# A change to a kernel

A Trainium2 kernel in raw Bass. Each change is traced through the code before it is run; then its result is given, and at the end why.

## The inputs

The reference program's inputs, by name, type and shape:

~~~text
x: float32 [4, 512, 512]
ctx_512: float32 [4, 512, 128]
L0_xattn_W0: float32 [8, 128, 64]
L0_xattn_a_self0: float32 [8, 64]
L0_xattn_a_neigh0: float32 [8, 64]
L0_xattn_b0: float32 [8, 64]
L0_xattn_W1: float32 [8, 512, 64]
L0_xattn_a_self1: float32 [8, 64]
L0_xattn_a_neigh1: float32 [8, 64]
L0_xattn_b1: float32 [8, 64]
L0_ffn_gate_w: float32 [16, 512]
L0_ffn_expert_up_w: float32 [16, 704, 512]
L0_ffn_expert_down_w: float32 [16, 512, 352]
L0_ffn_shared_up_w: float32 [1408, 512]
L0_ffn_shared_down_w: float32 [512, 704]
~~~

## The kernel

This version passes the check below. Parts that the changes do not touch are left out, as marked.

~~~python
import concourse.bass as bass
from concourse import mybir
from contextlib import ExitStack
def gat_then_experts(nc, x, ctxT, W0, as0, an0, b0, W1, as1, an1, b1, gateT, experts, out):
    f32 = mybir.dt.float32
    ALU = mybir.AluOpType
    ACT = mybir.ActivationFunctionType
    AX = mybir.AxisListType
    i32 = mybir.dt.int32
    f32r = mybir.dt.float32r
    G, N, D = x.shape
    P = 128
    NC = N // P
    H, F_IN, O = W0.shape
    KC = D // P
    TT = G * NC
    R = H * NC
# ... lines 18 to 21 left out
    HP = H // 2
    AHEAD_X = 6
    AHEAD_E = 4
    FREE = 2
    T = G * N
    E = gateT.shape[1]
    NGR, TOPG, TOPK = 4, 2, 4
    EG = E // NGR
    U = experts.shape[0]
    SH = U - E
    WL = experts.shape[2]
    DC = 3
    I = (WL - DC * D) // (2 * KC)
    LASTD = I - (DC - 1) * P
    SS = SH * TT
    RS = T * TOPK // P + E - 1
    PADS = P
    UP = KC * 2 * I
    PIECES = ((0, UP // 2), (UP // 2, UP), (UP, WL))
    NP_ = len(PIECES)
    x_v = x.rearrange("g (c p) d -> p (g c) d", p=P)
    ctx = ExitStack()
    with ctx:
        def sb(name, shape, dt=f32):
            return ctx.enter_context(nc.sbuf_tensor(name, shape, dt))
        def pb(name, shape, dt=f32):
            return ctx.enter_context(nc.psum_tensor(name, shape, dt))
        def sem(name):
            return ctx.enter_context(nc.semaphore(name))
        x_sb = sb("x_sb", [P, TT, D])
# ... lines 52 to 61 left out
        w1_sb = shared_space(KC * H * O).rearrange("p (k h o) -> p k h o", k=KC, h=H)
        att_bc = sb("att_bc", [P, 4, H * O])
        b_col = sb("b_col", [P, 2, HP])
        b_neg = sb("b_neg", [P, 2, HP])
        prod = sb("prod", [P, H * O])
        wa = sb("wa", [P, 1 + KC, 2 * H])
        ident = sb("ident", [P, P])
# ... lines 69 to 74 left out
        hT = shared_space(KC * N).rearrange("p (c n) -> p c n", c=KC)
# ... lines 76 to 78 left out
        t_sb = sb("t_sb", [P, 2, N])
# ... lines 80 to 94 left out
        gate_sb = sb("gate_sb", [P, KC, E])
        xg = sb("xg", [P, 2, D])
# ... lines 97 to 99 left out
        xT_hi = sb("xT_hi", [P, 2, KC, P], f32r)
        xT = [a[:].rearrange("p (k q) -> p k q", k=KC) for a in (pos, neg)]
        xT_lo = sb("xT_lo", [P, 2, KC, P], f32r)
# ... lines 103 to 116 left out
        first = sb("first", [P, E])
# ... lines 118 to 134 left out
        owner = sb("owner", [1, RS, E])
        prior = sb("prior", [1, RS])
        ctl = sb("ctl", [1, 3, RS], i32)
        ctl_f = sb("ctl_f", [1, 3, RS])
        gidx = sb("gidx", [P, 2], i32)
        sidx = sb("sidx", [P, 2], i32)
        sg = sb("sg", [P, I])
        hid = sb("hid", [P, I])
        hidT_hi = sb("hidT_hi", [P, DC, P], f32r)
        hidT_lo = sb("hidT_lo", [P, DC, P], f32r)
        up_sb = prod[:, 0:I]
# ... lines 146 to 151 stand in the diff
        BEFORE_COUNTS = TT // 2 - 1 - TT // 4
        tr_ps = pb("tr_ps", [P, 2, NC, P])
        o_ps = pb("o_ps", [P, 2, N])
        f_ps = pb("f_ps", [P, NC, H * O])
        def hidden_ps(a, b):
            return f_ps[:, 0, a * P:b * P].rearrange("p (c q) -> p c q", q=P)
        w_in = sem("w_in")
        x_in = [sem(f"x_in{g}") for g in range(G)]
        ctx_in = sem("ctx_in")
        t_out = sem("t_out")
        t_in = [sem(f"t_in{i}") for i in range(2)]
# ... lines 163 to 184 left out
        evac_done = sem("evac_done")
        mixed = sem("mixed")
        parts_ready = sem("parts_ready")
        elu_parts = sem("elu_parts")
        hT_ready = sem("hT_ready")
        h_turned = sem("h_turned")
        x2_ready = sem("x2_ready")
        stored = sem("stored")
        moe_set = sem("moe_set")
        moe_consts = sem("moe_consts")
        MC = 7
# ... lines 196 to 202 stand in the diff
        gate_in = sem("gate_in")
        turned = sem("turned")
        xT_ready = sem("xT_ready")
        xT_split = sem("xT_split")
        logits_done = sem("logits_done")
        route_step = sem("route_step")
        shift_done = sem("shift_done")
        exp_done = sem("exp_done")
        sel_ready = sem("sel_ready")
        counted = sem("counted")
        entry_ready = sem("entry_ready")
# ... lines 214 to 230 left out
        sp_waited, pool_waited, dve_waited, pe_waited = [sem(f"{n}_waited") for n in ("sp", "pool", "dve", "pe")]
        block = ctx.enter_context(nc.Block())
        @block.sync
        def _(sp):
            sp.dma_start(w0_sb[:, 0, :, :], W0.rearrange("h f o -> f h o")).then_inc(w_in, 16)
            for n, a in enumerate((as0, an0, as1, an1)):
                sp.dma_start(att_bc[:, n, :], a.rearrange("h o -> (h o)").partition_broadcast(P)).then_inc(w_in, 16)
            for k in range(KC):
                sp.dma_start(w1_sb[:, k, :, :], W1[:, k * P:(k + 1) * P, :].rearrange("h f o -> f h o")).then_inc(w_in, 16)
            for n, a in enumerate((b0, b1)):
                sp.dma_start(b_col[:, n, :], a.rearrange("(j i) o -> (i o) j", i=2),
                             allow_slow_non_contiguous=True).then_inc(w_in, 16)
            for g in range(G):
                sp.dma_start(x_sb[:, NC * g:NC * (g + 1), :], x_v[:, NC * g:NC * (g + 1), :]).then_inc(x_in[g], 16)
            for u in range(SH):
                if u:
                    sp.wait_ge(raw_in, 16 * u)
                sp.dma_start(w_stage[:, u * WL:(u + 1) * WL], experts[E + u, :, :]).then_inc(raw_in, 16)
            def load_context(g):
                sp.dma_start(ctx_sb[:], ctxT[bass.ds(g, 1), :, :].rearrange("a f n -> f (a n)")).then_inc(ctx_in, 16)
            def rows_out(L, l):
                sp.wait_ge(st_copied, L + 1)
                sp.dma_start(t_rows[l], st_sb[H:2 * H, :]).then_inc(t_out, 16)
                sp.wait_ge(t_out, 16 * L + 16)
            def row_in(L, l, h, i):
                if not (isinstance(L, int) and L == 0 and isinstance(h, int)):
                    sp.wait_ge(x_ready, R * L + NC * (h - 1))
                sp.dma_start(t_sb[:, i, :], t_rows[l, bass.ds(h, 1), :].rearrange("a n -> (a n)").partition_broadcast(P)).then_inc(t_in[i], 16)
            def graph(g, last=False):
                for l in range(2):
                    L = 2 * g + l
                    if l == 1:
# ... lines 263 to 265 left out
                        if not last:
                            sp.wait_ge(feat_done, L)
                            load_context(g + 1)
                    with sp.Fori(1, HP) as j:
# ... lines 270 to 272 left out
                    rows_out(L + 1, 0)
                    for i in range(2):
                        row_in(L + 1, 0, i, i)
            load_context(0)
            rows_out(0, 0)
            for i in range(2):
                row_in(0, 0, i, i)
            with sp.Fori(0, G - 1) as g:
                graph(g)
            graph(G - 1, last=True)
            sp.dma_start(gate_sb[:], gateT.rearrange("(k p) e -> p k e", p=P)).then_inc(gate_in, 16)
# ... lines 284 to 295 stand in the diff
            def load_expert(e, i, n):
                sp.wait_ge(raw_in, 16 * n)
                sp.sem_inc(sp_waited, 1)
                sp.wait_ge(lo_ready, NP_ * (n - 1))
                sp.dma_start(w_stage[:, i * WL:(i + 1) * WL],
                             experts[bass.ds(e, 1), :, :].rearrange("a p w -> p (a w)")).then_inc(raw_in, 16)
            load_tile(0, 0)
            load_tile(1, 1)
            for e in range(2):
                load_expert(e, e, SH + e)
            def store_tile(t, i):
                sp.wait_ge(y_ready, t + 1)
                sp.dma_start(out[bass.ds(t * P, P), :], y_sb[:, i, :]).then_inc(tile_out[i], 16)
            with sp.Fori(0, TT // 2 - 1) as j:
                for i in range(2):
                    sp.wait_ge(turned, TT + 2 * j + i + 1 + FREE)
                    load_tile(2 * j + i + 2, i)
                    store_tile(2 * j + i, i)
            for i in range(2):
                store_tile(TT - 2 + i, i)
            with sp.Fori(1, E // 2) as j:
                for i in range(2):
                    load_expert(2 * j + i, i, SH + 2 * j + i)
        @block.gpsimd
        def _(pool):
            nc.gpsimd.memset(ident[:], 0.0).then_inc(setup_pool, 1)
            pool.wait_ge(setup_pool, 1)
            nc.gpsimd.affine_select(out=ident[:], in_=ident[:], compare_op=ALU.not_equal, fill=1.0,
                                    base=0, pattern=[[-1, P]], channel_multiplier=1).then_inc(consts, 1)
            pool.sem_inc(T_done, RING)
            pool.sem_inc(parts_ready, FREE)
            pool.sem_inc(hT_ready, 1)
            nc.gpsimd.memset(ones[:], 1.0).then_inc(moe_set, 1)
            nc.gpsimd.memset(below[:], 1.0).then_inc(moe_set, 1)
            nc.gpsimd.memset(zrow[:], 0.0).then_inc(moe_consts, 1)
            pool.wait_ge(moe_set, 2)
            nc.gpsimd.affine_select(out=tri[:], in_=ones[:], compare_op=ALU.is_gt, fill=0.0, base=0,
                                    pattern=[[1, P]], channel_multiplier=-1).then_inc(moe_consts, 1)
            nc.gpsimd.affine_select(out=below[:], in_=below[:], compare_op=ALU.is_gt, fill=0.0, base=0,
                                    pattern=[[1, E], [-1, E]], channel_multiplier=0).then_inc(moe_consts, 1)
            exact = dict(allow_small_or_imprecise_dtypes=True)
            nc.gpsimd.iota(count[:], pattern=[[1, P]], base=0, channel_multiplier=0, **exact).then_inc(moe_consts, 1)
            nc.gpsimd.iota(count_p[:], pattern=[[P, E]], base=0, channel_multiplier=0, **exact).then_inc(moe_consts, 1)
            nc.gpsimd.iota(token[:], pattern=[[P, TT]], base=0, channel_multiplier=1, **exact).then_inc(moe_consts, 1)
            nc.gpsimd.iota(pad_row[:], pattern=[[1, 1]], base=T, channel_multiplier=1, **exact).then_inc(moe_consts, 1)
# ... lines 341 to 347 stand in the diff
                i, slot = (s // NC) % 2, s % RING
                if c == 0:
                    pool.wait_ge(t_in[i], 16 * (HP * L + j + s // RING + 1))
                    pool.wait_ge(scol_ready, H * L + h + 1)
                pool.wait_ge(T_done, R * L + RING * j + s + 1)
                pool.sem_inc(pool_waited, 1)
                nc.gpsimd.tensor_scalar(ring[:, slot, :], t_sb[:, i, :], scol[:, i, c:c + 1], 1.0,
                                        ALU.add, ALU.mult).then_inc(x_ready, 1)
            def head_pair(L, j, last):
                for s in range(RING):
                    if not (last and s + AHEAD_X >= RING):
                        sum_step(L, j, s + AHEAD_X)
                    if s % 2 == 0:
                        pool.wait_ge(rec_ready, R // 2 * L + HP * j + s // 2 + 1)
                        pool.sem_inc(pool_waited, 1)
                    nc.gpsimd.tensor_scalar(ring[:, s, :], ring[:, s, :], rec[:, s:s + 1], 1.0,
                                            ALU.mult, ALU.mult).then_inc(alpha_ready, 1)
            with pool.Fori(0, G) as g:
                for l in range(2):
# ... lines 367 to 369 left out
                    with pool.Fori(0, HP - 1) as j:
                        head_pair(L, j, False)
                    head_pair(L, HP - 1, True)
            pool.wait_ge(x2_ready, G * HP)
# ... lines 374 to 382 left out
            def shared_x_low(t, i):
                pool.wait_ge(xT_ready, TT + t + 1)
# ... lines 385 to 390 left out
            def shared_add(t, i, nth):
                pool.wait_ge(sum_copied, t + 1)
                pool.wait_ge(tile_out[i], 16 * nth + 16)
                pool.sem_inc(pool_waited, 1)
                nc.gpsimd.tensor_tensor(y_sb[:, i, :], sum_sb[:], x_sb[:, bass.ds(t, 1), :].rearrange("p a d -> p (a d)"),
                                        ALU.add).then_inc(y_ready, 1)
            def shared_tile(t, i, nth, first=False):
                shared_gate(2 * t)
                shared_hidden_low(2 * t)
                if not first:
                    shared_add(t - 1, 1 - i, nth)
                shared_gate(2 * t + 1)
                shared_x_low(t + 1, 1 - i)
                shared_hidden_low(2 * t + 1)
            def gather(r, i, copies):
                pool.wait_ge(turned, 2 * TT + r - 1 + FREE)
                nc.gpsimd.tensor_copy(gidx[:, i:i + 1], idx_tab[:, bass.ds(r, 1)]).then_inc(idx_copied, 1)
                pool.wait_ge(idx_copied, copies)
                pool.sem_inc(pool_waited, 1)
                nc.gpsimd.indirect_dma_start(xg[:, i, :], None, xn_rows, bass.IndirectOffsetOnAxis(ap=gidx[:, i:i + 1], axis=0),
                                             bounds_check=T + PADS - 1, oob_is_err=True).then_inc(xg_in[i], 16)
            def scatter(r, i, copies, first=False):
                nc.gpsimd.tensor_copy(sidx[:, i:i + 1], idx_tab[:, bass.ds(r, 1)]).then_inc(idx_copied, 1)
                if not first:
                    pool.wait_ge(added, 16 * r)
                pool.wait_ge(idx_copied, copies)
                pool.wait_ge(y_ready, TT + r + 1)
                pool.sem_inc(pool_waited, 1)
                nc.gpsimd.indirect_dma_start(out, bass.IndirectOffsetOnAxis(ap=sidx[:, i:i + 1], axis=0), y_sb[:, i, :], None,
                                             bounds_check=T + PADS - 1, oob_is_err=True, compute_op=ALU.add).then_inc(added, 16)
            shared_x_low(0, 0)
            shared_tile(0, 0, 0, first=True)
            with pool.Fori(0, TT // 2 - 1) as j:
# ... lines 424 to 441 left out
            with pool.Fori(1, (RS - 5) // 2) as j:
# ... lines 443 to 452 left out
        def _(act):
# ... lines 454 to 460 left out
            def elu_parts_step(L, l, j, i):
                half = slice(O * i, O * i + O)
                act.wait_ge(mixed, H * L + 2 * j + i + 1)
                if i == 0:
                    act.wait_ge(hT_ready, HP * L + j + 1)
                nc.scalar.activation(pos[half, :], o_ps[half, i, :], ACT.Relu, bias=b_col[half, l, bass.ds(j, 1)])
                nc.scalar.activation(neg[half, :], o_ps[half, i, :], ACT.Relu, scale=-1.0,
                                     bias=b_neg[half, l, bass.ds(j, 1)]).then_inc(parts_ready, 1)
                if i == 1:
                    act.wait_ge(parts_ready, H * L + 2 * j + 2 + FREE)
                    nc.scalar.activation(neg[:], neg[:], ACT.Exp, scale=-1.0).then_inc(elu_parts, 1)
            def head_pair(L, l, j, first, last):
                for s in range(RING):
                    r = RING * j + s
                    act.wait_ge(T_done, R * L + r + 1 + RING)
                    c = s % NC
                    nc.scalar.activation(eT[:, s // NC, :, c * P:(c + 1) * P], tr_ps[:, s % 2, :, :], ACT.Copy).then_inc(evac_done, 1)
                    if c == 0 and not first:
                        elu_parts_step(L, l, j - 1, s // NC)
                    if not (last and s + AHEAD_E >= RING):
                        exp_step(L, r + AHEAD_E, (s + AHEAD_E) % RING)
            def graph(g, last=False):
                for l in range(2):
# ... lines 484 to 487 left out
                    head_pair(L, l, 0, True, False)
                    with act.Fori(1, HP - 1) as j:
                        head_pair(L, l, j, False, False)
                    head_pair(L, l, HP - 1, False, True)
                    elu_parts_step(L, l, HP - 1, 0)
                    if l == 1 and not last:
                        exp_step(L + 1, 0, 0)
                        exp_step(L + 1, 1, 1)
                    elu_parts_step(L, l, HP - 1, 1)
                if not last:
                    exp_step(L + 1, 2, 2)
                    exp_step(L + 1, 3, 3)
            for s in range(AHEAD_E):
                exp_step(0, s, s)
            with act.Fori(0, G - 1) as g:
                graph(g)
            graph(G - 1, last=True)
            act.wait_ge(var2_done, 1)
            nc.scalar.activation(rstd[:], rstd[:], ACT.Sqrt).then_inc(std2_done, 1)
            def copy_turned(n, i):
                act.wait_ge(turned, n + 1 + FREE)
                nc.scalar.activation(xT[i], tr_ps[:, i, :, :], ACT.Copy).then_inc(xT_ready, 1)
            for u in range(SH):
                act.wait_ge(raw_in, 16 * (u + 1))
                for a, b in PIECES:
                    nc.scalar.activation(split[:, 2 * u * WL + a:2 * u * WL + b], w_stage[:, u * WL + a:u * WL + b], ACT.Copy).then_inc(hi_ready, 1)
                with act.Fori(0, TT // 4) as j:
                    for i in range(2):
                        copy_turned(u * (TT // 2) + 2 * j + i, i)
            act.wait_ge(shift_done, 1)
            nc.scalar.activation(score[:], score[:], ACT.Exp).then_inc(exp_done, 1)
            def split_high(i, p):
                a, b = PIECES[p]
                nc.scalar.activation(split[:, bass.ds(i * 2 * WL + a, b - a)], w_stage[:, bass.ds(i * WL + a, b - a)], ACT.Copy).then_inc(hi_ready, 1)
            def silu(s):
                act.wait_ge(up_done, s + 1)
                nc.scalar.activation(sg[:], o_ps[:, 0, 0:I], ACT.Silu).then_inc(silu_done, 1)
            def x_high(n, i):
                act.wait_ge(turned, TT + n + 1 + FREE)
                nc.scalar.activation(xT_hi[:, i, :, :], tr_ps[:, i, :, :], ACT.Copy).then_inc(xT_ready, 1)
            def hidden_high(s):
                act.wait_ge(hid_turned, s + 1)
                nc.scalar.activation(hidT_hi[:, 0:DC - 1, :], hidden_ps(0, DC - 1), ACT.Copy)
                nc.scalar.activation(hidT_hi[0:LASTD, DC - 1, :], f_ps[0:LASTD, 0, (DC - 1) * P:DC * P], ACT.Copy).then_inc(hidT_ready, 1)
            def shared_silu(s):
                act.wait_ge(up_done, s + 1)
                nc.scalar.activation(sg[:], o_ps[:, 0, 0:I], ACT.Silu)
                nc.scalar.activation(up_sb, o_ps[:, 1, 0:I], ACT.Copy).then_inc(silu_done, 1)
            def shared_x(t, i):
                act.wait_ge(turned, TT + t + 1 + FREE)
                nc.scalar.activation(xT_sb, tr_ps[:, i, :, :], ACT.Copy)
                nc.scalar.activation(xT_hi[:, i, :, :], tr_ps[:, i, :, :], ACT.Copy).then_inc(xT_ready, 1)
            def shared_hidden(s):
                act.wait_ge(hid_turned, s + 1)
                for out_, in_ in ((hidT, hidden_ps), (hidT_hi, hidden_ps)):
                    nc.scalar.activation(out_[:, 0:DC - 1, :], in_(0, DC - 1), ACT.Copy)
                    last = nc.scalar.activation(out_[0:LASTD, DC - 1, :], in_(DC - 1, DC)[0:LASTD].rearrange("p c q -> p (c q)"), ACT.Copy)
                last.then_inc(hidT_ready, 1)
            def shared_sum(t, first=False):
                act.wait_ge(down_done, SH * (t + 1))
                if not first:
                    act.wait_ge(y_ready, t)
                nc.scalar.activation(sum_sb[:], f_ps[:, 2, :], ACT.Copy).then_inc(sum_copied, 1)
            def shared_tile(t, i, first=False):
# ... lines 552 to 562 left out
            with act.Fori(1, TT // 2 - 1) as j:
# ... lines 564 to 576 left out
            def slot(r, i, last=False):
# ... lines 578 to 581 left out
                new = act.value_load(ctl[0:1, 2, bass.ds(r, 1)], min_val=0, max_val=1)
                with act.If(new):
                    expert = act.value_load(ctl[0:1, 0, bass.ds(r, 1)], min_val=0, max_val=E - 1)
# ... lines 585 to 597 left out
            with act.Fori(0, (RS - 1) // 2) as j:
# ... lines 599 to 602 left out
        def _(dve):
# ... lines 604 to 608 left out
            dve.wait_ge(w_in, 16 * (1 + KC + 6))
# ... lines 610 to 618 left out
            for t in range(TT):
                if t % NC == 0:
                    dve.wait_ge(x_in[t // NC], 16)
                last = nc.vector.bn_stats(stats[:, t, :], x_sb[:, t, :])
# ... lines 623 to 629 left out
            def score_step(L, j, k):
# ... lines 631 to 634 left out
                dve.wait_ge(z_ready, R // 2 * L + HP * j + k + 1)
                dve.sem_inc(dve_waited, 1)
# ... lines 637 to 640 left out
                        accum_out=mx[:, s + m:s + m + 1]).then_inc(e_ready, 1)
            def reciprocal_step(L, j, k):
                s = (2 * k) % RING
                dve.wait_ge(p_ready, R * L + RING * j + 2 * k + 2)
                nc.vector.reciprocal(rec[:, s:s + 2], rsum[:, s:s + 2]).then_inc(rec_ready, 1)
            def column_step(l, h, i):
                nc.vector.tensor_copy(scol[:, i, :], negs[:, l, :, bass.ds(h, 1)].rearrange("p c a -> p (c a)")).then_inc(scol_ready, 1)
            def weight_step(L, l, h, i):
                dve.wait_ge(parts_ready, H * L + h - 1 + FREE)
                nc.vector.tensor_copy(head_feat[:, i, :, :], feats[l][:, :, bass.ds(O * h, O)]).then_inc(head_feat_ready, 1)
            def elu_step(L, j):
# ... lines 652 to 673 stand in the diff
                if before:
                    dve.wait_ge(e_ready, R * 2 * g)
                for c in range(NC):
                    t = NC * g + c
                    nc.vector.tensor_scalar(nmask[:, c, :], x_sb[:, bass.ds(t, 1), :].rearrange("p a d -> p (a d)"),
                                            mv[:, bass.ds(t, 1), 0:1].rearrange("p a d -> p (a d)"),
                                            rstd[:, bass.ds(t, 1)], ALU.subtract, ALU.mult).then_inc(mask_step, 1)
                for c in range(NC):
                    dve.wait_ge(mask_step, 2 * NC * g + c + 1)
                    nc.vector.tensor_scalar(nmask[:, c, :], nmask[:, c, :], -1.0, -MASK, ALU.add, ALU.mult).then_inc(mask_step, 1)
            def copy_terms(L, before):
# ... lines 685 to 687 left out
                nc.vector.tensor_copy(st_sb[:], f_ps[0:2 * H, 3, :]).then_inc(st_copied, 1)
            def copy_columns(L, l):
                dve.wait_ge(s_turned, L + 1)
                nc.vector.tensor_copy(negs[:, l, :, :], f_ps[:, 2, 0:NC * 2 * H].rearrange("p (c h) -> p c h", c=NC)[:, :, 0:H]).then_inc(s_copied, 1)
                dve.wait_ge(s_copied, L + 1)
                for i in range(2):
                    column_step(l, i, i)
            def copy_features(L, l):
                dve.wait_ge(feat_done, L + 1)
                nc.vector.tensor_copy(feats[l][:], f_ps[:]).then_inc(feat_copied, 1)
                dve.wait_ge(feat_copied, L + 1)
            def add_residual(g):
                for j in range(HP):
                    dve.wait_ge(h_turned, HP * g + j + 1)
                    xt = x_sb[:, bass.ds(NC * g, NC), j * P:(j + 1) * P]
# ... lines 703 to 711 stand in the diff
                L = 2 * g + 1
# ... lines 713 to 719 stand in the diff
                    copy_terms(L + 1, True)
                head_pair(L, 1, HP - 1, False, True)
                weight_step(L, 1, H - 1, 1)
                if not last:
                    copy_columns(L + 1, 0)
# ... lines 725 to 737 stand in the diff
            graph(G - 1, last=True)
            add_residual(G - 1)
            steps = [0]
            def step(ins):
                steps[0] += 1
                ins.then_inc(route_step, 1)
                return steps[0]
            def after(n):
                dve.wait_ge(route_step, n)
            def wide(ap, n):
                return ap.unsqueeze(len(ap.shape)).to_broadcast(list(ap.shape) + [n])
            dve.wait_ge(x2_ready, G * HP)
            for t in range(TT):
                n = step(nc.vector.bn_stats(stats[:, t, :], x_sb[:, t, :]))
            after(n)
            for t in range(TT):
                n = step(nc.vector.bn_aggr(mv[:, t, :], stats[:, t, :]))
            after(n)
# ... lines 756 to 767 stand in the diff
            dve.wait_ge(logits_done, TT)
            logits = f_ps[:, 3, 0:TT * E].rearrange("p (t e) -> p t e", e=E)
            after(step(nc.vector.tensor_reduce(out=rmax[:], in_=logits, op=ALU.max, axis=AX.X)))
            nc.vector.tensor_tensor(score[:], logits, wide(rmax[:], E), ALU.subtract).then_inc(shift_done, 1)
            dve.wait_ge(exp_done, 1)
            after(step(nc.vector.tensor_reduce(out=rtot[:], in_=score[:], op=ALU.add, axis=AX.X)))
            after(step(nc.vector.reciprocal(rtot[:], rtot[:])))
            after(step(nc.vector.tensor_tensor(score[:], score[:], wide(rtot[:], E), ALU.mult)))
            def ranks(out_, in_, scratch, n):
                last = step(nc.vector.memset(out_, 0.0))
                for f in range(n):
# ... lines 779 to 799 left out
            after(step(nc.vector.tensor_copy(load[:], f_ps[:, 1, 0:E])))
# ... lines 801 to 806 left out
            after(step(nc.vector.tensor_tensor(place[:], f_ps[:, 3, 0:TT * E].rearrange("p (t e) -> p t e", e=E),
# ... lines 808 to 843 left out
            after(step(nc.vector.tensor_scalar(idx_f[:], f_ps[:, 1, 0:RS], pad_row[:, 0:1], None, ALU.add)))
            step(nc.vector.tensor_copy(w_tab[:], f_ps[:, 1, RS:2 * RS]))
# ... lines 846 to 848 left out
            def split_low(i, p, count_before):
                a, b = PIECES[p]
                dve.wait_ge(hi_ready, count_before + p + 1)
                nc.vector.tensor_tensor(split[:, bass.ds((i * 2 + 1) * WL + a, b - a)], w_stage[:, bass.ds(i * WL + a, b - a)],
                                        split[:, bass.ds(i * 2 * WL + a, b - a)].bitcast(f32), ALU.subtract).then_inc(lo_ready, 1)
# ... lines 854 to 856 left out
            def x_low(r, i):
                dve.wait_ge(xT_ready, 2 * TT + r + 1)
                nc.vector.tensor_tensor(xT_lo[:, i, :, :], tr_ps[:, i, :, :], xT_hi[:, i, :, :].bitcast(f32), ALU.subtract).then_inc(xT_split, 1)
            def hidden_low(r):
                dve.wait_ge(hidT_ready, SS + r + 1)
                nc.vector.tensor_tensor(hidT_lo[:, 0:DC - 1, :], hidden_ps(0, DC - 1), hidT_hi[:, 0:DC - 1, :].bitcast(f32), ALU.subtract)
                nc.vector.tensor_tensor(hidT_lo[0:LASTD, DC - 1, :], f_ps[0:LASTD, 0, (DC - 1) * P:DC * P],
                                        hidT_hi[0:LASTD, DC - 1, :].bitcast(f32), ALU.subtract).then_inc(hidT_split, 1)
            def weigh(r, i, first=False):
# ... lines 866 to 870 left out
                nc.vector.tensor_scalar(y_sb[:, i, :], f_ps[:, 2, :], w_tab[:, bass.ds(r, 1)], None, ALU.mult).then_inc(y_ready, 1)
            def shared_add_last():
                dve.wait_ge(down_done, SS)
                dve.wait_ge(tile_out[1], 16 * (TT // 2))
                nc.vector.tensor_tensor(y_sb[:, 1, :], f_ps[:, 2, :], x_sb[:, TT - 1, :], ALU.add).then_inc(y_ready, 1)
            def slot(r, i, first=False, last=False):
# ... lines 877 to 886 left out
                new = dve.value_load(ctl[0:1, 2, bass.ds(r, 1)], min_val=0, max_val=1)
                with dve.If(new):
                    expert = dve.value_load(ctl[0:1, 0, bass.ds(r, 1)], min_val=0, max_val=E - 1)
# ... lines 890 to 909 left out
            with dve.Fori(1, (RS - 1) // 2) as j:
# ... lines 911 to 915 left out
        def _(pe):
            pe.wait_ge(consts, 1)
            pe.wait_ge(w_in, 16 * (1 + KC + 6))
            pe.wait_ge(wa_ready, 1)
            def transpose_step(L, j, s, wait_copy=True):
                r = RING * j + s
                pe.wait_ge(alpha_ready, R * L + r + 1)
                if wait_copy:
                    pe.wait_ge(evac_done, R * L + r - 1)
                for m in range(NC):
                    last = nc.tensor.transpose(tr_ps[:, s % 2, m, :], ring[:, s % RING, m * P:(m + 1) * P], ident[:])
                last.then_inc(T_done, 1)
            def mix_step(L, h, i, m):
                if m == 0:
                    pe.wait_ge(evac_done, R * L + NC * h + NC)
                    pe.wait_ge(head_feat_ready, H * L + h + 1)
                    pe.wait_ge(parts_ready, H * L + h - 1 + FREE)
# ... lines 933 to 936 left out
            def head_pair(L, j, last):
                for s in range(RING):
                    if not (last and s + NC >= RING):
                        transpose_step(L, j, s + NC)
                    mix_step(L, 2 * j + s // NC, s // NC, s % NC)
            def rows(w, k):
                return w[:, k, :, :].rearrange("p h o -> p (h o)")
            def terms_turned(L):
                pe.wait_ge(st_copied, L + 1)
                pe.sem_inc(pe_waited, 1)
                for c in range(NC):
                    last = nc.tensor.transpose(f_ps[:, 2, c * 2 * H:(c + 1) * 2 * H], st_sb[:, c * P:(c + 1) * P], ident[0:2 * H, 0:2 * H])
                last.then_inc(s_turned, 1)
            def terms_even(g):
# ... lines 951 to 953 left out
                nc.tensor.matmul(f_ps[0:2 * H, 3, :], wa[:, 0, :], ctx_sb[:], start=True, stop=True).then_inc(st_done, 1)
            def features_even(g):
                terms_turned(2 * g)
                for c in range(2):
                    nc.tensor.matmul(f_ps[:, c, :], ctx_sb[:, c * P:(c + 1) * P], rows(w0_sb, 0), start=True, stop=True)
                nc.tensor.matmul(f_ps[:, 3, :], ctx_sb[:, 3 * P:4 * P], rows(w0_sb, 0), start=True, stop=True)
            def features_even_rest(g):
                pe.wait_ge(s_copied, 2 * g + 1)
                nc.tensor.matmul(f_ps[:, 2, :], ctx_sb[:, 2 * P:3 * P], rows(w0_sb, 0), start=True, stop=True).then_inc(feat_done, 1)
            def features_odd(g, first):
                L = 2 * g + 1
                if not first:
                    pe.wait_ge(x2_ready, HP * g)
                def terms(k):
                    return nc.tensor.matmul(f_ps[0:2 * H, 3, :], wa[:, 1 + k, :], hT[:, k, :], start=(k == 0), stop=(k == KC - 1))
                def features(c, k):
                    return nc.tensor.matmul(f_ps[:, c, :], hT[:, k, c * P:(c + 1) * P], rows(w1_sb, k), start=(k == 0), stop=(k == KC - 1))
                for k in range(KC - 1):
                    pe.wait_ge(hT_ready, HP * (L - 1) + k + 2)
                    terms(k)
                for k in range(KC - 1):
                    features(0, k)
                pe.wait_ge(hT_ready, HP * (L - 1) + KC + 1)
                terms(KC - 1).then_inc(st_done, 1)
                features(0, KC - 1)
                terms_turned(L)
                for k in range(KC):
                    features(1, k)
                pe.wait_ge(s_copied, L + 1)
                for c in (2, 3):
                    for k in range(KC):
                        last = features(c, k)
                last.then_inc(feat_done, 1)
            def nodes_back(g, last):
                if not last:
                    pe.wait_ge(feat_copied, 2 * g + 3)
                for j in range(HP):
                    pe.wait_ge(hT_ready, HP * (2 * g + 1) + j + 2)
                    for c in range(NC):
                        done = nc.tensor.transpose(f_ps[:, j, c * P:(c + 1) * P], hT[:, j, c * P:(c + 1) * P], ident[:])
# ... lines 994 to 1004 stand in the diff
                L = 2 * g + 1
                for s in range(NC):
                    transpose_step(L, 0, s, wait_copy=s >= 2)
                head_pair(L, 0, False)
                if not last:
                    terms_even(g + 1)
                with pe.Fori(1, HP - 1) as j:
                    head_pair(L, j, False)
                if not last:
                    features_even(g + 1)
                head_pair(L, HP - 1, True)
                if not last:
                    features_even_rest(g + 1)
            terms_even(0)
            features_even(0)
            features_even_rest(0)
            graph(0, first=True)
            with pe.Fori(1, G - 1) as g:
                graph(g)
            graph(G - 1, last=True)
# ... lines 1025 to 1042 stand in the diff
                nc.tensor.matmul(f_ps[:, 3, 0:E], tri[:], sel[:, 0, :], start=True, stop=True)
                nc.tensor.matmul(f_ps[:, 3, E:TT * E], tri[:], sel[:, 1:TT, :].rearrange("p t e -> p (t e)"), start=True, stop=False)
                for t in reversed(range(TT - 1)):
                    nc.tensor.matmul(f_ps[:, 3, (t + 1) * E:TT * E].rearrange("p (t e) -> p t e", e=E), ones[:],
                                     sel[:, t:t + 1, :].to_broadcast([P, TT - 1 - t, E]), start=False, stop=(t == 0))
                for t in range(TT):
                    last = nc.tensor.matmul(f_ps[:, 1, 0:E], ones[:], sel[:, t, :], start=(t == 0), stop=(t == TT - 1))
                last.then_inc(counted, 1)
            def enter(t, i, first=False, last=False):
                pe.wait_ge(entry_ready, t + 1)
                for k in range(TOPK):
                    done = nc.tensor.matmul(f_ps[:, 1, 0:2 * RS], row_hot[:, i, k, :],
# ... lines 1055 to 1057 left out
            def turn(n, i, arrived, count):
                pe.wait_ge(arrived, count)
                for k in range(KC):
                    last = nc.tensor.transpose(tr_ps[:, i, k, :], xg[:, i, k * P:(k + 1) * P], ident[:])
                last.then_inc(turned, 1)
            def up(n, i, s, half):
                pe.wait_ge(xT_split, n + 1)
                for part in range(2):
                    for k in range(KC):
                        at = half * 2 * WL + (2 * k + part) * I
                        hi, lo = split[:, bass.ds(at, I)], split[:, bass.ds(at + WL, I)]
                        nc.tensor.matmul(o_ps[:, part, 0:I], xT_hi[:, i, k, :], hi, start=(k == 0), stop=False)
                        nc.tensor.matmul(o_ps[:, part, 0:I], xT_hi[:, i, k, :], lo, start=False, stop=False)
                        last = nc.tensor.matmul(o_ps[:, part, 0:I], xT_lo[:, i, k, :], hi, start=False, stop=(k == KC - 1))
                last.then_inc(up_done, 1)
            def down(s, half, free, first=True, final=True, load=lambda: None):
                pe.wait_ge(hidT_split, s + 1)
                if free is not None:
                    pe.wait_ge(y_ready, free)
                for c in range(DC):
# ... lines 1078 to 1081 left out
                    hi, lo = split[0:rows, bass.ds(at, D)], split[0:rows, bass.ds(at + WL, D)]
                    nc.tensor.matmul(f_ps[:, 2, :], hidT_hi[0:rows, c, :], hi, start=(first and c == 0), stop=False)
                    nc.tensor.matmul(f_ps[:, 2, :], hidT_hi[0:rows, c, :], lo, start=False, stop=False)
                    last = nc.tensor.matmul(f_ps[:, 2, :], hidT_lo[0:rows, c, :], hi, start=False, stop=(final and c == DC - 1))
                last.then_inc(down_done, 1)
                return loaded
            def turn_hidden(s):
                pe.wait_ge(hid_ready, s + 1)
                for c in range(DC):
                    rows = P if c < DC - 1 else LASTD
                    last = nc.tensor.transpose(f_ps[0:rows, 0, c * P:(c + 1) * P], hid[:, c * P:c * P + rows], ident[:])
# ... lines 1093 to 1123 left out
            with pe.Fori(1, BEFORE_COUNTS) as j:
# ... lines 1125 to 1132 left out
            with pe.Fori(BT + 1, TT // 2 - 2) as j:
# ... lines 1134 to 1136 left out
            def expert_of(r):
                return pe.value_load(ctl[0:1, 0, bass.ds(r, 1)], min_val=0, max_val=E - 1)
# ... lines 1139 to 1155 left out
            with pe.Fori(0, (RS - 3) // 2) as j:
# ... lines 1157 to 1172 left out
def kernel(**inputs):
# ... lines 1174 to 1178 left out
    P, D, I, E = 128, 512, 352, 16
# ... lines 1180 to 1186 left out
    S = 2 * I
# ... lines 1188 to 1202 left out
~~~

## The check

Each version is built for the chip and then run in the instruction-level simulator with its race detector on. The run must end, and the outputs must be finite and agree with the reference within bounds. A version can fail by a data race, a semaphore race, a deadlock, NaN or inf, wrong values, a read of memory that it has not written, or a refusal by the build. The simulator fills memory that was never written with NaN and refuses most reads of bytes that still belong to an earlier tile. The race detector takes semaphore waits and drains, with what follows from them, as order. Queue order serves between TensorE's matmuls and transposes, except in the row-tile case below; on another engine it does not order a compute instruction's write after an earlier compute instruction's read, whatever the distance. It also counts as data races, when nothing orders them, two engines on one PSUM bank and 32-partition quadrant, reads included; two matmuls from different row tiles of one tiling mode into one bank and quadrant; and two Pool instructions in which different Q7 cores both read or both write the same 16 partitions, the cores being counted from each operand's start partition. A wait on an engine's compute instruction covers its earlier compute instructions. Most reads of SBUF or PSUM bytes last written under another tensor's name are refused, padding included.

## Change 1, to the kernel above

~~~diff
--- before.py
+++ after.py
@@ -146,6 +146,7 @@
         hidT = neg[:, 0:DC * P].rearrange("p (c q) -> p c q", q=P)
         xT_sb = pos[:].rearrange("p (c q) -> p c q", q=P)
         sum_sb = ctx_sb
+        rows_sb = [xg[:, 0, :], xg[:, 1, :], t_sb[:, 0, :], t_sb[:, 1, :]]
         y_sb = t_sb
         zrow = sb("zrow", [PADS, D])
         xn_rows = nc.dram_tensor("xn_rows", [T + PADS, D], f32, kind="Internal").ap()
@@ -196,7 +197,7 @@
         var2_done = sem("var2_done")
         std2_done = sem("std2_done")
         xn_ready = sem("xn_ready")
-        xn_out = [sem(f"xn_out{i}") for i in range(2)]
+        xn_out = [sem(f"xn_out{i}") for i in range(4)]
         tile_in = [sem(f"tile_in{i}") for i in range(2)]
         pads_out = sem("pads_out")
         tile_out = [sem(f"tile_out{i}") for i in range(2)]
@@ -284,12 +285,12 @@
             sp.wait_ge(moe_consts, MC)
             sp.dma_start(xn_rows[T:T + PADS, :], zrow[:]).then_inc(pads_out, 16)
             sp.dma_start(out[T:T + PADS, :], zrow[:]).then_inc(pads_out, 16)
-            with sp.Fori(0, TT // 2) as j:
-                for i in range(2):
-                    sp.wait_ge(xn_ready, 2 * j + i + 1)
-                    sp.dma_start(xn_rows[bass.ds((2 * j + i) * P, P), :], xg[:, i, :]).then_inc(xn_out[i], 16)
-            for i in range(2):
-                sp.wait_ge(xn_out[i], 16 * (TT // 2 + 1))
+            with sp.Fori(0, TT // 4) as j:
+                for i in range(4):
+                    sp.wait_ge(xn_ready, 4 * j + i + 1)
+                    sp.dma_start(xn_rows[bass.ds((4 * j + i) * P, P), :], rows_sb[i]).then_inc(xn_out[i], 16)
+            for i in range(4):
+                sp.wait_ge(xn_out[i], 16 * (TT // 4 + 1))
             sp.wait_ge(turned, TT + FREE)
             def load_tile(t, i):
                 sp.dma_start(xg[:, i, :], xn_rows[bass.ds(t * P, P), :]).then_inc(tile_in[i], 16)
@@ -341,7 +342,7 @@
             for i in range(2):
                 pool.sem_inc(tile_out[i], 16)
             pool.sem_inc(turned, FREE)
-            for i in range(2):
+            for i in range(4):
                 pool.sem_inc(xn_out[i], 16)
             def sum_step(L, j, s):
                 h, c = 2 * j + s // NC, s % NC
@@ -652,22 +653,23 @@
                 dve.wait_ge(elu_parts, HP * L + j + 1)
                 nc.vector.scalar_tensor_tensor(hT[:, bass.ds(j, 1), :].rearrange("p a n -> p (a n)"), neg[:], -1.0, pos[:],
                                                ALU.add, ALU.add).then_inc(hT_ready, 1)
-            def head_pair(L, l, j, first, last, after_scores=lambda: None, before_weights=lambda: None):
+            def head_pair(L, l, j, first, last, residual=None):
                 for k in range(1, HP):
                     score_step(L, j, k)
                     reciprocal_step(L, j, k - 1)
                     if k % 2 == 1 and not last:
                         column_step(l, 2 * j + k // 2 + 2, k // 2)
-                    if k == 1:
-                        after_scores()
                     if k == 1 and not first:
                         weight_step(L, l, 2 * j - 1, 1)
                     if k == 3:
-                        before_weights()
+                        if first:
+                            copy_features(L, l)
                         weight_step(L, l, 2 * j, 0)
                 if not last:
                     score_step(L, j + 1, 0)
                 reciprocal_step(L, j, HP - 1)
+                if residual is not None:
+                    dve.wait_ge(h_turned, HP * residual)
                 if not first:
                     elu_step(L, j - 1)
             def mask(g, before):
@@ -703,9 +705,11 @@
                     nc.vector.tensor_tensor(xt, xt, f_ps[:, j, :].rearrange("p (c q) -> p c q", c=NC), ALU.add).then_inc(x2_ready, 1)
             def graph(g, first=False, last=False):
                 L = 2 * g
-                head_pair(L, 0, 0, True, False, after_scores=(lambda: None) if first else (lambda: add_residual(g - 1)))
+                head_pair(L, 0, 0, True, False)
                 with dve.Fori(1, HP - 1) as j:
-                    head_pair(L, 0, j, False, False)
+                    head_pair(L, 0, j, False, False, None if first else g)
+                if not first:
+                    add_residual(g - 1)
                 head_pair(L, 0, HP - 1, False, True)
                 weight_step(L, 0, H - 1, 1)
                 elu_step(L, HP - 1)
@@ -713,7 +717,7 @@
                 copy_terms(L, True)
                 copy_columns(L, 1)
                 score_step(L, 0, 0)
-                head_pair(L, 1, 0, True, False, before_weights=lambda: copy_features(L, 1))
+                head_pair(L, 1, 0, True, False)
                 with dve.Fori(1, HP - 1) as j:
                     head_pair(L, 1, j, False, False)
                 if not last:
@@ -725,13 +729,10 @@
                     mask(g + 1, True)
                     score_step(L + 1, 0, 0)
                 elu_step(L, HP - 1)
-                if not last:
-                    copy_features(L + 1, 0)
             copy_terms(0, False)
             copy_columns(0, 0)
             mask(0, False)
             score_step(0, 0, 0)
-            copy_features(0, 0)
             graph(0, first=True)
             with dve.Fori(1, G - 1) as g:
                 graph(g)
@@ -756,12 +757,13 @@
             nc.vector.tensor_scalar(rstd[:], mv[:, :, 1], EPS, None, ALU.add).then_inc(var2_done, 1)
             dve.wait_ge(std2_done, 1)
             after(step(nc.vector.reciprocal(rstd[:], rstd[:])))
-            with dve.Fori(0, TT // 2) as j:
-                for i in range(2):
-                    t = 2 * j + i
-                    dve.wait_ge(turned, t - 1 + FREE)
+            with dve.Fori(0, TT // 4) as j:
+                for i in range(4):
+                    t = 4 * j + i
+                    if i >= 1:
+                        dve.wait_ge(turned, t - 3 + FREE)
                     dve.wait_ge(xn_out[i], 16 * j + 16)
-                    nc.vector.tensor_scalar(xg[:, i, :], x_sb[:, bass.ds(t, 1), :].rearrange("p a d -> p (a d)"),
+                    nc.vector.tensor_scalar(rows_sb[i], x_sb[:, bass.ds(t, 1), :].rearrange("p a d -> p (a d)"),
                                             mv[:, bass.ds(t, 1), 0:1].rearrange("p a d -> p (a d)"),
                                             rstd[:, bass.ds(t, 1)], ALU.subtract, ALU.mult).then_inc(xn_ready, 1)
             dve.wait_ge(moe_consts, MC)
@@ -994,11 +996,12 @@
                     done.then_inc(h_turned, 1)
             def graph(g, first=False, last=False):
                 L = 2 * g
+                for s in range(NC):
+                    transpose_step(L, 0, s, wait_copy=s >= 2)
+                head_pair(L, 0, False)
                 if not first:
                     nodes_back(g - 1, False)
-                for s in range(NC):
-                    transpose_step(L, 0, s, wait_copy=s >= 2)
-                with pe.Fori(0, HP - 1) as j:
+                with pe.Fori(1, HP - 1) as j:
                     head_pair(L, j, False)
                 head_pair(L, HP - 1, True)
                 features_odd(g, first)
@@ -1025,18 +1028,23 @@
             nodes_back(G - 1, True)
             pe.wait_ge(x2_ready, HP * G)
             pe.wait_ge(gate_in, 16)
-            with pe.Fori(0, TT // 2) as j:
-                for i in range(2):
-                    pe.wait_ge(xn_ready, 2 * j + i + 1)
-                    for k in range(KC):
-                        last = nc.tensor.transpose(tr_ps[:, i, k, :], xg[:, i, k * P:(k + 1) * P], ident[:])
-                    last.then_inc(turned, 1)
-                for i in range(2):
-                    pe.wait_ge(xT_ready, 2 * j + i + 1)
-                    for k in range(KC):
-                        last = nc.tensor.matmul(f_ps[:, 3, bass.ds((2 * j + i) * E, E)], xT[i][:, k, :], gate_sb[:, k, :],
-                                                start=(k == 0), stop=(k == KC - 1))
-                    last.then_inc(logits_done, 1)
+            def turn_tile(t, i):
+                pe.wait_ge(xn_ready, t + 1)
+                for k in range(KC):
+                    last = nc.tensor.transpose(tr_ps[:, i % 2, k, :], rows_sb[i][:, k * P:(k + 1) * P], ident[:])
+                last.then_inc(turned, 1)
+            def tile_logits(t, i):
+                pe.wait_ge(xT_ready, t + 1)
+                for k in range(KC):
+                    last = nc.tensor.matmul(f_ps[:, 3, bass.ds(t * E, E)], xT[i][:, k, :], gate_sb[:, k, :],
+                                            start=(k == 0), stop=(k == KC - 1))
+                last.then_inc(logits_done, 1)
+            with pe.Fori(0, TT // 4) as j:
+                for i in range(0, 4, 2):
+                    for n in range(2):
+                        turn_tile(4 * j + i + n, i + n)
+                    for n in range(2):
+                        tile_logits(4 * j + i + n, n)
             def counts():
                 pe.wait_ge(moe_consts, MC)
                 pe.wait_ge(sel_ready, 1)
~~~

### Trace

1. Hunks in order.
 - `rows_sb` names four slots: `xg` 0 and 1, `t_sb` 0 and 1.
 - `xn_out` grows from 2 to 4 semaphores.
 - SP stores normalised rows in TT//4 trips of four and waits on four semaphores.
 - Pool pre-increments four `xn_out`.
 - DVE `head_pair` loses its callbacks. `copy_features` moves into k == 3 when `first`, and an optional wait on `h_turned` precedes `elu_step`.
 - DVE `graph`: `add_residual(g - 1)` moves after the j loop of layer 0, and the early `copy_features(.., 0)` calls go.
 - DVE normalisation loop: four slots, with `turned` waited on only for i >= 1.
 - PE `graph`: `nodes_back(g - 1)` moves after the first head pair.
 - PE gate loop: four slots, `tr_ps` and `xT` still indexed by two.

2. Shapes and names. `t_sb` is [P, 2, N] and `xg` is [P, 2, D]. The kernel sets D = 512. H*O = 512 fills an `f_ps` bank, KC = 4, and `tr_ps` with NC = 4 is indexed by k up to KC - 1, so N = NC*P = 512 = D. Both tensors are created before line 146. Two more semaphores are a small growth against the 256 on the core, of which some are reserved. The slots keep their own tensor names, and DVE writes each before PE or SP reads it under that name.

3. Does moving `copy_features(L, 0)` break RAW on `feats[0]`? The first reader in layer 0 is `weight_step(L, l, 2 * j, 0)` at k == 3, directly after the copy, and `copy_features` ends with `dve.wait_ge(feat_copied, L + 1)`. The other `weight_step` at k == 1 is under `not first`. For WAR on `feats[0]`, the copy waits on `feat_done`. PE raises that after mix steps which waited on the `head_feat_ready` of the earlier reads, so the reads are ordered.

4. Can PE overwrite `f_ps` while the delayed copy reads it? For g >= 1 the next `f_ps` writer is `nodes_back(g - 1, False)`, which waits `feat_copied >= 2(g-1)+3 = 2g+1`, the value this copy produces. For g = 0 it is `features_odd(0, True)`, whose first write waits `hT_ready >= 2`. One comes from Pool and the second from `elu_step(0, 0)` in head pair 1, after the copy on DVE. A wait on DVE's instruction covers its earlier ones.

5. Does the moved `nodes_back` lose its input? It reads `hT` of layer 2g-1, with `hT_ready` waits up to HP*2g + 1, all raised before graph g. The first `elu_step` of graph g runs in head pair 1, after `dve.wait_ge(h_turned, HP * residual)` = HP*g. After `nodes_back(g-1)` that count is exactly HP*g, so the WAR on `hT` is closed.

6. Can PE and DVE block each other there? PE `head_pair(L, 0)` needs `weight_step` of head 1, issued at k == 1 of DVE's pair 1, before the new wait. It also transposes r = 8..11, needing reciprocals k = 0 and 1 of pair 1, also before the wait. DVE's last reciprocal of pair 1 needs exps of r = 14, 15, which ACT issues after evacuating r = 10 and 11, both already transposed. `elu_step(L, 0)` itself depends on ACT's step for head 1, placed behind the evacuation of r = 12, which PE turns after `nodes_back`; the new wait is therefore not the later one. The bodies of `score_step` and `exp_step` are partly left out, but no cycle shows in the printed lines.

7. `add_residual(g - 1)` reads `f_ps` after `h_turned`, and `features_odd` waits `x2_ready >= HP*g` before writing those banks. No PE write to `f_ps` lies between.

8. SP and `xn_out`. Trip j waits `xn_ready >= 4j+i+1`, then stores slot i. Pool gives 16 initially, and the stores bring each semaphore to 16*(TT//4 + 1), matching the final wait. DVE's `xn_out[i] >= 16*j + 16` means the store of trip j-1 from this slot has landed: trip 0 needs 16, trip 1 needs 32.

9. PE gate loop. `turn_tile` transposes tile t from `rows_sb[i]` into `tr_ps` half i % 2, then raises `turned`. Reuse of `tr_ps` halves follows `tile_logits`, which waits `xT_ready >= t + 1` for both tiles, so ACT's reads precede the next pair. `xT[i]` gets n = 0 or 1. The logits order keeps t increasing.

10. DVE normalisation loop: is each slot free of PE's previous read before it is rewritten? `turned` starts at FREE = 2, so tile t has been turned at `turned >= t + 3`. Tile t overwrites the slot of tile t-4, which needs `turned >= t - 4 + 3 = t - 1`. The code waits `t - 3 + FREE = t - 1`, the right value, but only under `if i >= 1:`.
 - j = 0: t = 1, 2, 3 wait 0, 1, 2, all met by the initial value; the slots are fresh.
 - j = 1, i = 0: t = 4 rewrites `xg[:, 0, :]`, last read by PE for tile 0. It needs `turned >= 3`; no such wait is made. The last one, at t = 3, asked for 2.
 - j = 1, i = 1..3: values 4, 5, 6 cover tiles 1, 2, 3.
 - j = 2, i = 0: t = 8 needs tile 4 turned (7); the highest earlier wait was 6.
 - Last trip, i = 0: again one tile short.

11. Does another line close t = 4? The remaining wait is `dve.wait_ge(xn_out[i], 16 * j + 16)` = 32 on slot 0. It is met by Pool's increment and SP's DMA of tile 0. That DMA waited only on `xn_ready >= 1`, raised by DVE, not on PE. PE's read of tile 0 hangs on `xn_ready`, `gate_in` and `x2_ready`. The Trainium skill's architecture page says the engines run in parallel and are ordered only through semaphores. So nothing orders PE's transposes of tile 0 before DVE's write of tile 4. The loop runs at least a second trip, since TT = 4G and G covers a first, middle and last graph.

12. Later users of `t_sb`: SP waits for all four stores and `turned >= TT + FREE` before `load_tile`, so `y_sb` writes come after the turned chain. The first DVE write to `t_sb` follows `x2_ready`, which hangs on PE's last transposes and so on Pool's reads of `t_sb`.

13. Weighing. The graph-loop moves close on `feat_copied`, `h_turned` and `x2_ready`. The one open access is the write to `rows_sb[0]` from the second trip, against PE's read of the same bytes. Even if PE usually gets there first, no semaphore orders the pair, so the detector should report a data race between PE and DVE on `xg`. Forecast: a data race.

Verdict before the run: it fails with a data race (chance of passing: 4 in 100).

### Result

The version failed with a data race.

~~~text
RaceCondition: Single-core race (core 0)
WRITE(xg) without proper synchronization with prior op READ(xg) which is PE instruction #1477, but this WRITE is only synchronized with PE instructions through #1476.
Prior Instruction I-7228 :  PE Matmult wait:S[xn_ready]>=R[PE_tmp_7225] out=[dt.float32@tr_ps_set:[[1024, 128], [1, 128]]] in=[dt.float32@ident_set:[[128, 128], [1, 128]], dt.float32@xg_set:[[1024, 128], [1, 128]]] start_tensor_calc=True stop_tensor_calc=True is_transpose=True tile_size=(128, 128) tile_position=(0, 0) 
Current Instruction I-4381 : DVE TensorScalarPtr out=[dt.float32@xg_set:[[1024, 128], [1, 512]]] in=[dt.float32@x_sb_set:R[DVE_tmp_4388][[8192, 128], [1, 512]], dt.float32@mv_set:R[DVE_tmp_4394][[32, 128], [1, 1]], dt.float32@rstd_set:R[DVE_tmp_4398][[16, 128], [1, 1]]] op0=AluOpType.subtract reverse0=False op1=AluOpType.mult reverse1=False apply_transpose=False is_tensor_scalar_addr=False is_scalar_tensor_tensor=False is_tensor_tensor_scan=False negate_second_output=False  update:S[xn_ready]++1
~~~

## Trying a fix

Step 10 found it. The prior READ is PE #1477, I-7228, a transpose of `xg` slot 0 behind `xn_ready`; the current WRITE, DVE I-4381, is synchronised only through PE #1476. The slot-0 write needs its own `turned` wait, with a count that is never negative.

~~~diff
--- before.py
+++ after.py
@@ -761,6 +761,5 @@
                 for i in range(4):
                     t = 4 * j + i
-                    if i >= 1:
-                        dve.wait_ge(turned, t - 3 + FREE)
+                    dve.wait_ge(turned, t - 2 + FREE)
                     dve.wait_ge(xn_out[i], 16 * j + 16)
                     nc.vector.tensor_scalar(rows_sb[i], x_sb[:, bass.ds(t, 1), :].rearrange("p a d -> p (a d)"),
~~~

Every tile t now waits for `turned >= t`, so tile t - 3, and with it the slot's old tile t - 4, has been turned. Tile t - 3 was written earlier, so no cycle arises. Tile 0 waits for 0, a value the failing version already used at tile 1. The reuse gives up one tile of lookahead. A fault after this loop, in the reuse of `t_sb` as `y_sb`, remains possible, though steps 8, 9 and 12 hold. Chance of passing: 88 in 100.

The patched version passed the check.

With a wait on slot 0 the check reports nothing more; the patched version was not run on a chip. The patch also raises the counts of slots 1 to 3 by one, so the pass alone does not show that their old counts were enough; the count in step 10 does. The patch cures the race but adds more order than needed: from t = 3 it asks for tile t - 3, where the slot's old tile t - 4 would do. The four slots and the graph-loop moves stay.

## Why change 1 failed

The deciding rule, from the architecture page that step 11 names, is that only semaphores order engines, so each reader of a slot needs a wait that covers it. Before the change, the two-slot loop had the unconditional `dve.wait_ge(turned, t - 1 + FREE)`. Without its guard, the changed wait would ask for -1 at t = 0, which is probably why the guard exists. On a chip. If PE lags, it could transpose tile 4's data as tile 0's (not run).

The trace in hindsight. Step 10 decided it, and step 11 excluded the other candidate line. The message's strides settle the trip count: 8192 / 512 gives TT = 16, so four trips, and slot 0 was refilled without the needed wait at t = 4, 8 and 12. Step 6 rests on left-out score and exp bodies and on RING, whose definition is not printed. The patched version keeps the moved graph-loop lines as change 1 has them and passed, so the simulator raised nothing against what steps 3 to 7 conclude.

To carry over. When a buffer ring is widened and a slot's wait would turn negative in the first trip, check that a guard on the slot index does not drop the wait in later trips too. For each reader of the slot, name the wait that covers it, directly or through a chain of waits: here a store's completion said nothing about PE's read.
